# A change to a kernel

A Trainium2 kernel in raw Bass. Each change is traced through the code before it is run; then its result is given, and at the end why.

## The inputs

The reference program's inputs, by name, type and shape:

~~~text
x: float32 [6250, 64]
src: int32 [206250]
dst: int32 [206250]
edge_attr_48: float32 [206250, 48]
edge_type_3: int32 [206250]
L0_gnn_u: float32 [1, 16]
L0_gnn_W1: float32 [112, 256]
L0_gnn_b1: float32 [256]
L0_gnn_W2: float32 [256, 64]
L0_gnn_b2: float32 [64]
L1_gnn_W: float32 [128, 64]
L1_gnn_b: float32 [64]
L2_gnn_W_att: float32 [64, 512]
L2_gnn_att_src: float32 [8, 64]
L2_gnn_att_dst: float32 [8, 64]
L2_gnn_bias_att: float32 [64]
L2_gnn_W1: float32 [64, 128]
L2_gnn_b1: float32 [128]
L2_gnn_W2: float32 [128, 64]
L2_gnn_b2: float32 [64]
L2_gnn_ln1_g: float32 [64]
L2_gnn_ln1_b: float32 [64]
L2_gnn_ln2_g: float32 [64]
L2_gnn_ln2_b: float32 [64]
L3_gnn_W_rel: float32 [3, 64, 64]
L3_gnn_W_self: float32 [64, 64]
L3_gnn_b_self: float32 [64]
~~~

## The kernel

This version passes the check below. Parts that the changes do not touch are left out, as marked.

~~~python
import concourse.bass as bass
from concourse import mybir
from contextlib import ExitStack
f32, i32, bf16 = mybir.dt.float32, mybir.dt.int32, mybir.dt.bfloat16
ALU = mybir.AluOpType
ACT = mybir.ActivationFunctionType
X = mybir.AxisListType.X
P = 128
D = 64
FE = 48
HEADS = 8
HD = HEADS * D
HALF = 26
NACC = 4
JB = 7
# ... lines 16 to 39 left out
class Chain:
    KINDS = ("c", "hw", "sw") + tuple(f"side{n}{t}" for n in range(4) for t in ("", "hw"))
    UNIT = {k: 1 if k == "c" or k[-1].isdigit() else 16 for k in KINDS}
    def __init__(self, nc, ctx, name, loops=0):
        self.nc, self.ctx, self.name = nc, ctx, name
        self.loops, self.steps, self.prev = loops, [], None
    def prepare(self):
        used = {s[2] for s in self.steps} | ({"c", "pace"} if self.loops else set())
        self.sem = {k: self.ctx.enter_context(self.nc.semaphore(f"{self.name}_{k}")) for k in sorted(used)}
# ... lines 49 to 54 left out
    def add(self, engine, fn, kind="c", n=1, join=False):
        self.steps.append((engine, fn, kind, n, join))
    def beside(self, engine, fn, dma=0, lane=0, join=False):
# ... lines 58 to 64 left out
        before = "c"
# ... lines 66 to 108 left out
def build(nc, x, src, dst, edge_attr, edge_type, w0a, b0a, w0b, b0b, w1, b1, watt, att_s, att_d, batt, wf1, bf1, wf2,
# ... lines 110 to 161 left out
    with top:
        def sb(name, shape, dt=f32, ctx=top):
            return ctx.enter_context(nc.sbuf_tensor(name, shape, dt))
        def sem(name, into=None):
            if into is None:
                return top.enter_context(nc.semaphore(name))
            into.append(nc.alloc_semaphore(name))
            return into[-1]
# ... lines 170 to 172 left out
        banks = top.enter_context(nc.psum_tensor("banks", [P, 8, 512], f32))
        ps = [banks[:, b, :] for b in range(8)]
# ... lines 175 to 182 left out
        part_no = sb("partition_number", [P, 1])
# ... lines 184 to 192 left out
        def bc(ap, shape):
            return ap.to_broadcast(shape)
# ... lines 195 to 243 left out
        def tiles(bank, n, w=D):
# ... lines 245 to 299 left out
        def loads(e, i):
            a = node_rows(e, xs, x) + load_runs(e, src_i, src) + load_runs(e, dst_i, dst)
            a.append(e.dma_start(src0[:, 0:TF], src[0:P * TF].rearrange("(p t) -> p t", t=TF)))
            col = src.unsqueeze(1)
            with nc.allow_non_contiguous_dma(reason="one column of indices"):
                a.append(e.dma_start(src0[0:REST, TF:T], col[P * TF:E, :]))
# ... lines 306 to 318 left out
        def constants(e, i):
            e.iota(iota[:, :], [[1, P]], base=0, channel_multiplier=0, allow_small_or_imprecise_dtypes=True)
            e.iota(part_no[:, :], [[0, 1]], base=0, channel_multiplier=1, allow_small_or_imprecise_dtypes=True)
# ... lines 322 to 330 left out
        def same_a(e, i):
            e.tensor_tensor(same[:, 1:T], dst_i[:, 1:T], dst_i[:, 0:T - 1], ALU.is_equal)
            e.tensor_tensor(same[:, 0:1], dst_i[:, 0:1], prev_d[:, :], ALU.is_equal)
# ... lines 334 to 340 left out
        ch.add(V, lambda e, i: e.tensor_tensor(prevf[:, :], edge_f[:, 1:2], edge_f[:, 2:3], ALU.is_equal))
# ... lines 342 to 355 left out
        both = sb("both", [P, J, D + FE], f32, nd)
        part = sb("part", [P, J, D], f32, nd)
        cum = sb("cum", [P, P], f32, nd)
        before = sb("before", [P, 1], f32, nd)
# ... lines 360 to 406 left out
        def ends(e, i):
# ... lines 408 to 410 left out
            e.scalar_tensor_tensor(block1[0:HI, :], bc(part_no[0:HI, 0:1], [HI, HEADS]), float(HEADS), iota[0:HI, 0:HEADS],
# ... lines 412 to 417 left out
        def over_128(e, i):
            e.tensor_scalar(endtile_i[0:HI, :], endtile_i[0:HI, :], 7, None, ALU.logical_shift_right)
            return e.tensor_scalar(num4_i[0:HI, :], cnt4[0:HI, :], float(P - 1), None, ALU.add)
# ... lines 421 to 432 left out
        def padding(e, i):
            e.scalar_tensor_tensor(pad4[0:HI, :], num4[0:HI, :], float(P), cnt4[0:HI, :], ALU.mult, ALU.subtract)
# ... lines 435 to 443 left out
        def quad_rows(e, i):
            e.reciprocal(rdeg[:, :], rdeg[:, :])
            e.scalar_tensor_tensor(node4[0:HI, :].rearrange("p (b d) -> p b d", d=BN),
                                   bc(thru4[0:HI, :].unsqueeze(2), [HI, NC4, BN]), float(BN),
# ... lines 448 to 455 left out
        def quad_hots(e, i):
            e.tensor_tensor(hot_hi[0:HI, 0, :, :], bc(ps[7][0:HI, 0:KW4].unsqueeze(1), [HI, NC4, KW4]),
                            bc(thru4_f[0:HI, 0, :].unsqueeze(2), [HI, NC4, KW4]), ALU.is_equal)
            return e.tensor_tensor(hot_lo[0:HI, :, :], bc(ps[7][0:HI, 0:P].unsqueeze(1), [HI, NC4, P]),
                                   bc(thru4_f[0:HI, 1, :].unsqueeze(2), [HI, NC4, P]), ALU.is_equal)
# ... lines 461 to 490 left out
        def quad_first(e, i):
            e.tensor_scalar(base4[:, :], ps[5][:, 0:KW4], float(BN), None, ALU.mult)
            e.tensor_scalar(k4[:, :], iota[:, 0:KW4], float(P), part_no[:, 0:1], ALU.mult, ALU.add)
            return e.tensor_copy(skip4[:, :], ps[5][:, KW4:2 * KW4])
        tail0.add(V, quad_first)
        tail0.add(V, lambda e, i: e.scalar_tensor_tensor(skip4[:, :], k4[:, :], float(P), skip4[:, :], ALU.mult,
                                                         ALU.subtract))
        tail0.add(V, lambda e, i: e.tensor_scalar(first4_i[:, :], skip4[:, :], float(EP), None, ALU.min))
# ... lines 499 to 501 left out
        tail0.add(V, lambda e, i: e.tensor_scalar(row4_i[:, :], row4_f[:, :], -float(BN), None, ALU.add))
        tail0.prepare()
        with ExitStack() as ctx:
# ... lines 505 to 557 left out
            with nc.Block() as block:
# ... lines 559 to 655 left out
                def _(e):
# ... lines 657 to 676 left out
                    e.scalar_tensor_tensor(dig_j, dig_p, -float(J), src_z, ALU.mult, ALU.add).then_inc(s_digits, 1)
# ... lines 678 to 685 left out
                    for a in range(ZA):
                        e.scalar_tensor_tensor(dig_v[:, :, :, a], dig_a, float(a), dig_p, ALU.is_equal, ALU.mult)
                    e.scalar_tensor_tensor(dig_v[:, :, :, ZA], dig_a, -float(ZB), dig_j, ALU.mult, ALU.add)\
# ... lines 689 to 701 left out
                    def spread(hh, h, m):
# ... lines 703 to 707 left out
                        e.tensor_tensor(place0[b], bc(ps[7][:, 0:P].unsqueeze(1), [P, ZA, P]),
                                        bc(dig[h][:, m, 0:ZA].unsqueeze(2), [P, ZA, P]), ALU.is_equal)
                        for n, t in enumerate((pack[h][:, HS + m, :], left0[0][:, m, :], left0[1][:, m, :])):
                            last = e.scalar_tensor_tensor(spread0[b][n], bc(ps[7][:, 0:ZB].unsqueeze(2), [P, ZB, W0]),
                                                          dig[h][:, m, ZA:ZA + 1], bc(t.unsqueeze(1), [P, ZB, W0]),
                                                          ALU.is_equal, ALU.mult)
                        last.then_inc(s_spread, 1)
                    with e.Fori(0, LOOPS) as i:
                        for h in range(2):
# ... lines 717 to 719 left out
                            for k, (lo, hi) in enumerate(GROUPS):
# ... lines 721 to 724 left out
                                for r in range(lo, hi):
                                    e.scalar_tensor_tensor(scr[4 * m + r - lo][:, :], ps[5][:, (r - lo) * P:(r - lo + 1) * P],
                                                           sfs[h][:, r:r + 1], lower[:, :], ALU.is_equal, ALU.mult,
                                                           accum_out=dups[h][:, r:r + 1])
                                e.tensor_tensor(eq[m][:, 0:n, :], ps[5][:, 0:n * P].rearrange("p (r j) -> p r j", j=P),
                                                bc(sfs[h][:, lo:hi].unsqueeze(2), [P, n, P]), ALU.is_equal)\
# ... lines 731 to 736 left out
                            e.tensor_scalar(dups[h][:, :], dups[h][:, :], 0.0, None, ALU.is_equal).then_inc(s_dup, 1)
# ... lines 738 to 1041 left out
        with ExitStack() as ctx:
# ... lines 1043 to 1059 left out
            colf = sb("columns", [P, HB], f32, ctx)
# ... lines 1061 to 1072 left out
            (s_ld, s_cols, s_split, s_unp, s_wt, s_code, s_hot, s_built, s_evac, s_prod, s_scan, s_post, s_postc, s_zero) = (
                sem(f"quad_{n}", retired4) for n in (
                    "loads", "columns", "parts", "unpacked", "window_t", "codes", "onehots", "built", "evacuated",
# ... lines 1076 to 1094 left out
            with nc.Block() as block:
# ... lines 1096 to 1132 left out
                def _(e):
# ... lines 1134 to 1142 left out
                    def unpack(w):
# ... lines 1144 to 1150 left out
                        e.tensor_scalar(w_out[:, :], w_node[:, :], float(BN) - 0.5, 512.0, ALU.is_gt, ALU.mult)\
# ... lines 1152 to 1154 left out
                        e.scalar_tensor_tensor(w_f[:, 1, :], w_i[:, 1, :], float(BN), w_node[:, :], ALU.mult, ALU.add)\
# ... lines 1156 to 1169 left out
                    def hots(i, s, q):
                        g = (2 * i + s) * NQD + q
                        e.wait_ge(s_built, g + 1)
                        for u in range(4):
                            n = 4 * q + u
                            e.tensor_scalar(hlo[slot(q)][:, u, :], cols[:, 0:P], code[s][:, 0, n:n + 1], None, ALU.is_equal)
                            last = e.tensor_scalar(hcd[slot(q)][:, u, :], cols[:, :], code[s][:, 1, n:n + 1], None,
                                                   ALU.is_equal)
# ... lines 1178 to 1191 left out
                    def turn(e, i, s):
                        if real(i, s, 0):
                            e.wait_ge(s_code, 2 * i + s + 1)
                            for q in range(NQD - 1):
                                hots(i, s, q)
                                if q == 1:
                                    e.wait_ge(s_gsum, 2 * i + s + 1)
                                    e.tensor_tensor(gnode[s][:, :, :], bc(node_t[s][:, :].unsqueeze(2), [P, GP, BN]),
                                                    bc(iota[:, 0:BN].unsqueeze(1), [P, GP, BN]), ALU.is_equal)\
# ... lines 1201 to 1400 left out
        with ExitStack() as ctx:
# ... lines 1402 to 1459 left out
            (s_w, s_att, s_wlog, s_tr, s_ht, s_asd, s_pk, s_hx, s_const, s_thru, s_rows, s_cnt, s_idx,
# ... lines 1461 to 1466 left out
            (s_w1, s_copy, s_mean, s_pt, s_ptc, s_dense, s_x, s_sq, s_var, s_root, s_h, s_eps) = (
# ... lines 1468 to 1478 left out
            with nc.Block() as block:
# ... lines 1480 to 1542 left out
                def _(e):
# ... lines 1544 to 1568 left out
                    def product(c):
# ... lines 1570 to 1578 left out
                        last.then_inc(s_dense, 1)
                    def turn_h(c):
# ... lines 1581 to 1583 left out
                        for k, (a, b) in enumerate(PARTS):
                            if c:
                                e.wait_ge(s_ht, 2 * (c - 1) + k + 1)
# ... lines 1587 to 1589 left out
                    def logits(c):
# ... lines 1591 to 1595 left out
                        for k, (a, b) in enumerate(PARTS):
                            e.wait_ge(s_ht, 2 * c + k + 1)
# ... lines 1598 to 1617 left out
                    for w in range(KW):
# ... lines 1619 to 1621 left out
                        elif w == 0:
                            e.wait_ge(s_ht, 2 * NCH)
# ... lines 1624 to 1628 left out
                def _(e):
# ... lines 1630 to 1648 left out
                    def copy_pair(c):
                        if c:
                            e.wait_ge(s_dense, c)
# ... lines 1652 to 1658 left out
                    def copy_h(c):
                        if c:
                            e.wait_ge(s_log2, c)
                        for k, (a, b) in enumerate(PARTS):
                            e.wait_ge(s_tr, 2 * c + k + 1)
                            e.copy(ht[:, a * P:b * P], ps[2 + k][0:D, 0:(b - a) * P]).then_inc(s_ht, 1)
# ... lines 1665 to 1701 left out
                def _(e):
# ... lines 1703 to 1718 left out
                    e.tensor_scalar(blk16[:, :], blk[:, :], float(BD), None, ALU.mult).then_inc(s_cnt, 1)
                    e.tensor_scalar(blk_i[:, :], blk[:, :], float(NB - 1), None, ALU.min).then_inc(s_cnt, 1)
                    e.wait_ge(s_cnt, KW + 1)
                    e.tensor_scalar(start_i[:, :], tile_f[:, :], float(P), float(EP), ALU.mult, ALU.min).then_inc(s_cnt, 1)
                    e.tensor_scalar(tile_i[:, :], tile_f[:, :], float(T - 1), None, ALU.min).then_inc(s_cnt, 1)
# ... lines 1724 to 1729 left out
                    e.tensor_scalar(list_f[:, 0:KW], where_i[:, 0, :], float(ROW), None, ALU.mult).then_inc(s_place, 1)
# ... lines 1731 to 1735 left out
                    e.scalar_tensor_tensor(gcnt[:, :], gcnt[:, :], float(QUAD), gidx[:, :], ALU.add, ALU.add)\
                     .then_inc(s_gate, 1)
                    e.wait_ge(s_gate, NG2 + 1)
                    e.tensor_scalar(gate_i[:, :], gcnt[:, :], float(QUAD), None, ALU.max).then_inc(s_gate, 1)
# ... lines 1740 to 1753 left out
                    for r in range(GROUP):
                        e.tensor_scalar(eqh[r][:, :], heads, prow[:, 0, r:r + 1], None, ALU.is_equal).then_inc(s_sel, 1)
                        e.tensor_scalar(eqd[r][:, :], digit[0], prow[:, SPLITS, r:r + 1], None, ALU.is_equal)\
                         .then_inc(s_sel, 1)
                    for n in range(1, SPLITS):
                        e.wait_ge(s_sel, 2 * GROUP + (n - 1) * GROUP)
                        for r in range(GROUP):
                            e.scalar_tensor_tensor(eqh[r][:, :], heads, prow[:, n, r:r + 1], eqh[r][:, :], ALU.is_equal,
                                                   ALU.add).then_inc(s_sel, 1)
                    for r in range(GROUP):
                        e.scalar_tensor_tensor(eqd[r][:, :], digit[1], prow[:, SPLITS + 1, r:r + 1], eqd[r][:, :],
                                               ALU.is_equal, ALU.add).then_inc(s_sel, 1)
# ... lines 1766 to 1772 left out
                    def centre(c):
                        e.wait_ge(s_dense, c + 1)
# ... lines 1775 to 1854 left out
        with ExitStack() as ctx:
# ... lines 1856 to 1899 left out
            with nc.Block() as block:
# ... lines 1901 to 2031 left out
                def _(e):
# ... lines 2033 to 2125 left out
                    for v, (g, q) in enumerate(UNITS):
                        e.tensor_scalar(at_i[0:BP, v:v + 1], klast[0:BP, g:g + 1], float(BD // UD), float(q), ALU.mult,
# ... lines 2128 to 2163 left out
        with ExitStack() as ctx:
# ... lines 2165 to 2181 left out
            with nc.Block() as block:
# ... lines 2183 to 2208 left out
                def _(e):
# ... lines 2210 to 2216 left out
                    def weights(v):
# ... lines 2218 to 2221 left out
                        e.tensor_scalar(den[v % 2][0:BP, :], den[v % 2][0:BP, :], 1e-16, float(HEADS), ALU.add, ALU.mult)\
# ... lines 2223 to 2253 left out
                    e.scalar_tensor_tensor(src_i[:, :], typ[:, :], float(NP), src_i[:, :], ALU.mult, ALU.add)
# ... lines 2255 to 2304 left out
        with ExitStack() as ctx:
# ... lines 2306 to 2316 left out
            rel = [sb(f"relations{k}", [P, 3, JB, D], f32, ctx) for k in range(2)]
# ... lines 2318 to 2322 left out
            s_rel = [sem(f"relations_stored{k}") for k in range(2)]
            (s_c1, s_q1, s_g1, s_r1, s_n1, s_x1, s_xb, s_xt, s_xc, s_up, s_hid, s_down, s_c2, s_q2, s_g2, s_r2, s_n2,
             s_c3, s_q3, s_r3, s_h, s_ht, s_hc, s_mul, s_ev, s_w3, s_v1, s_v2, s_v3) = (sem(f"nodes_{n}") for n in (
                "att_centred", "att_squared", "att_gained", "att_root", "att_scaled", "x1", "x1_and_bias", "x1_turned",
                "x1_t_copied", "hidden", "hidden_relu", "ffn", "ffn_centred", "ffn_squared", "ffn_gained", "ffn_root",
                "ffn_added", "x_centred", "x_squared", "x_root", "h", "h_turned", "h_t_copied", "relations",
# ... lines 2329 to 2336 left out
            with nc.Block() as block:
                @block.sync
                def _(e):
# ... lines 2340 to 2343 left out
                    for c in range(NCH):
                        e.wait_ge(s_ev, 2 * NR * (c + 1))
                        for r in range(3):
                            e.dma_start(per_node(y3_d[r * NP:(r + 1) * NP, :])[:, span(c), :], rel[c % 2][:, r, :, :])\
                             .then_inc(s_rel[c % 2], 16)
                    e.wait_ge(s_w3, 32)
                    for k in range(2):
                        e.wait_ge(s_rel[k], 48 * ((NCH + 1 - k) // 2))
# ... lines 2352 to 2449 left out
                def _(e):
# ... lines 2451 to 2472 left out
                    def copy_h(c):
                        for k, (a, b) in enumerate(PARTS):
                            e.wait_ge(s_ht, 2 * c + k + 1)
# ... lines 2476 to 2478 left out
                    def relations_out(c, k):
# ... lines 2480 to 2483 left out
                        if k == 0 and c > 1:
                            e.wait_ge(s_rel[c % 2], 48 * (c // 2))
# ... lines 2486 to 2508 left out
                            square(s_c3, 3 * (t - 2) + 3, hs, 2, t - 2, s_q3, s_v3, 0)
                        if t >= 3:
                            relations_out(t - 3, 2)
                            relations_out(t - 3, 3)
                @block.tensor
                def _(e):
                    def turn_x1(c):
                        e.wait_ge(s_x1, c + 1)
                        for k, (a, b) in enumerate(PARTS):
                            if c:
                                e.wait_ge(s_xc, 2 * (c - 1) + k + 1)
                            if c > 2:
                                e.wait_ge(s_hc, 2 * (c - 3) + k + 1)
                            for j in range(a, b):
                                last = e.transpose(ps[k][0:D, (j - a) * P:(j - a + 1) * P], x1[:, c * JB + j, :], ident[:, :])
                            last.then_inc(s_xt, 1)
                    def up(c):
                        for k, (a, b) in enumerate(PARTS):
                            e.wait_ge(s_xc, 2 * c + k + 1)
                            if c:
                                e.wait_ge(s_hid, 2 * (c - 1) + k + 1)
                            e.matmul(ps[2 + k][:, 0:(b - a) * P], wf1_s[:, :], xt[:, a * P:b * P], start=True, stop=True)\
                             .then_inc(s_up, 1)
                    def down(c):
                        if c:
                            e.wait_ge(s_c2, 3 * (c - 1) + 1)
                        for k, (a, b) in enumerate(PARTS):
                            e.wait_ge(s_hid, 2 * c + k + 1)
                            for j in range(a, b):
                                last = e.matmul(ps[4][:, j * D:(j + 1) * D], hid[:, j * P:(j + 1) * P], wf2_s[:, :],
                                                start=True, stop=True)
                        last.then_inc(s_down, 1)
                    def turn_h(c):
                        e.wait_ge(s_h, c + 1)
                        for k, (a, b) in enumerate(PARTS):
                            e.wait_ge(s_xc, 2 * min(c + 2, NCH - 1) + k + 1)
                            if c:
                                e.wait_ge(s_hc, 2 * (c - 1) + k + 1)
                            for j in range(a, b):
                                last = e.transpose(ps[k][0:D, (j - a) * P:(j - a + 1) * P], hs[:, c * JB + j, :], ident[:, :])
                            last.then_inc(s_ht, 1)
                    def relate(c, k):
                        a, b = ROUNDS3[k]
                        n = NR * c + k
                        e.wait_ge(s_hc, 2 * c + (1 if b <= PARTS[0][1] else 2))
                        if n > 2:
                            e.wait_ge(s_ev, 2 * (n - 2))
                        for j in range(a, b):
                            last = e.matmul(ps[5 + n % 3][:, (j - a) * 4 * D:(j - a + 1) * 4 * D], ht[:, j * P:(j + 1) * P],
                                            w3_s[:, :], start=True, stop=True)
                        last.then_inc(s_mul, 1)
                    e.wait_ge(s_w3, 32)
                    for t in range(1, NCH + 3):
                        if t < NCH + 1:
                            turn_x1(t - 1)
                            up(t - 1)
                            down(t - 1)
                        if t >= 3:
                            turn_h(t - 3)
                            for k in range(NR):
                                relate(t - 3, k)
        with ExitStack() as ctx:
            ND = 5
            NGA = HALF - ND
            LP = T // (2 * HALF)
            NDT = 2 * LP * ND
            SLOTS = HALF + 1
            NJ = J // JB
            WJ = JB * D
            WR = 3 * D
            PAIRS = [(0, 2), (2, 4), (4, ND)]
            NPR = len(PAIRS)
            NPART = 3
            CB = [(c, min(c + P, NDT)) for c in range(0, NDT, P)]
            g = [sb(f"rows_l3_{h}", [P, HALF, D], f32, ctx) for h in range(2)]
            keep, sums = (sb(n, [P, D, SLOTS], f32, ctx) for n in ("same_by_feature", "sums_by_feature"))
            parts3 = sb("h_parts", [P, NPART, J * D], bf16, ctx)
            w3_s = sb("w3_again", [D, 4 * D], f32, ctx)
            dig = sb("dense_digits", [P, 5, NDT], f32, ctx)
            dig_i = sb("dense_digits_i", [P, NDT], i32, ctx)
# ... lines 2589 to 2595 stand in the diff
            spent = [0]
            def borrow(n):
                spent[0] += n
                return spare[:, spent[0] - n:spent[0]]
            prod = [borrow(WJ).rearrange("p (j f) -> p j f", f=D) for b in range(2)]
            hrow = borrow(ND * D).rearrange("p (m f) -> p m f", f=D)
# ... lines 2602 to 2616 stand in the diff
                k = h - n
                return i + k // 2, k % 2
            def real(i, h):
                return not isinstance(i, int) or 0 <= 2 * i + h < 2 * LP
            def sweep(turn, after):
                def run_all(e):
                    for h in range(2):
                        turn(e, 0, h)
                    with e.Fori(0, LP - 2) as i:
                        for h in range(2):
                            turn(e, i + 1, h)
                    for h in range(2):
                        turn(e, LP - 1, h)
                    for h in range(after):
                        turn(e, LP, h)
                return run_all
            def bank_t(k):
                return ps[6][0:D, k * 2 * P:(k + 1) * 2 * P] if k < 2 else ps[7][0:D, 2 * WR:2 * WR + P]
            with nc.Block() as block:
                @block.scalar
                def _(e):
                    def stage_index(hh, h):
                        e.copy(idx[h][:, :], src_i[:, bass.ds(hh * HALF, HALF)]).then_inc(s_idx, 1)
                    def body(i, h, more):
                        hh = i * 2 + h
                        e.wait_ge(s_rows[h], i * 16 * NGA + 16 * NGA)
                        e.wait_ge(s_dense, hh * NPR + NPR)
                        e.wait_ge(s_scan, hh + 1)
                        e.copy(turned[:, :, 0], sums[:, :, HALF])
                        e.copy(turned[:, :, 1:SLOTS], g[h][:, :, :].rearrange("p r f -> p f r"))
                        e.copy(keep[:, :, 1:SLOTS], bc(same[:, bass.ds(hh * HALF, HALF)].unsqueeze(1), [P, D, HALF]))\
                         .then_inc(s_turned, 1)
                        if more:
                            e.wait_ge(s_turned, hh + 1)
                            stage_index(hh + 2, h)
                        e.wait_ge(s_scan, hh + 2)
                        e.wait_ge(s_st[h], i * 16 + 16)
                        e.copy(run[h][:, :, :], sums[:, :, 1:SLOTS].rearrange("p f r -> p r f")).then_inc(s_back, 1)
                    e.sem_inc(s_back, 1)
                    for h in range(2):
                        stage_index(h, h)
                    with e.Fori(0, LP - 1) as i:
                        for h in range(2):
                            body(i, h, True)
                    for h in range(2):
                        body(LP - 1, h, False)
                @block.gpsimd
                def _(e):
                    with e.Fori(0, LP) as i:
                        for h in range(2):
                            hh = i * 2 + h
                            e.wait_ge(s_idx, hh + 1)
                            e.sem_inc(s_pace, 1)
                            for r in range(NGA):
                                e.indirect_dma_start(g[h][:, r, :], None, y3_d,
                                                     bass.IndirectOffsetOnAxis(ap=idx[h][:, r:r + 1], axis=0))\
                                 .then_inc(s_rows[h], 16)
                @block.sync
                def _(e):
                    for h in range(2):
                        e.dma_start(per_edge(run_d)[:, h:h + 1, :], xs[:, 0:1, :]).then_inc(s_st[h], 16)
                    e.dma_start(w3_s[:, :], w3).then_inc(s_w3, 16)
                    e.wait_ge(s_codec, len(CB))
                    for a, b in CB:
                        e.dma_start(srct_d[a * P:b * P].rearrange("(t p) -> t p", p=P), code_t[0:b - a, a:a + P])\
                         .then_inc(s_codest, 16)
                    e.wait_ge(s_codest, 16 * len(CB))
                    def load(i, h):
                        e.dma_start(rowb[h][:, :], srct_d[bass.ds(count(i, h) * ND * P, ND * P)].partition_broadcast(P))\
                         .then_inc(s_code_row[h], 16)
                    def store(i, h):
                        e.wait_ge(s_back, count(i, h) + 2)
                        e.dma_start(per_edge(run_d)[:, bass.ds(count(i, h) * HALF, HALF), :], run[h][:, :, :])\
                         .then_inc(s_st[h], 16)
                    def load_ahead(i, h):
                        e.wait_ge(s_hot, count(i, h) * NJ + NJ)
                        load(i + 1, h)
                    for h in range(2):
                        load(0, h)
                    for h in range(2):
                        e.wait_ge(s_st[h], 16)
                    load_ahead(0, 0)
                    with e.Fori(0, LP - 2) as i:
                        load_ahead(i, 1)
                        store(i, 0)
                        load_ahead(i + 1, 0)
                        store(i, 1)
                    load_ahead(LP - 2, 1)
                    for i in (LP - 2, LP - 1):
                        for h in range(2):
                            store(i, h)
                    for h in range(2):
                        e.wait_ge(s_st[h], 16 * (LP + 1))
                @block.vector
                def _(e):
                    e.memset(sums[:, :, HALF:SLOTS], 0.0)
                    e.memset(keep[:, :, 0:1], 0.0).then_inc(s_scan, 1)
                    e.sem_inc(s_masked, 2)
                    e.sem_inc(s_hrow, 2)
                    e.sem_inc(s_htc, NPR)
                    def digits():
                        row, typ, p, j1, code = (dig[:, n, :] for n in range(5))
                        e.tensor_copy(row.rearrange("p (h r) -> p h r", r=ND),
                                      src_i[:, :].rearrange("p (h r) -> p h r", r=HALF)[:, :, NGA:HALF]).then_inc(s_dig, 1)
                        e.wait_ge(s_dig, 1)
                        e.tensor_scalar(typ, row, NP - 0.5, None, ALU.is_gt)
                        e.tensor_scalar(p, row, 2 * NP - 0.5, None, ALU.is_gt).then_inc(s_dig, 1)
                        e.wait_ge(s_dig, 2)
                        e.tensor_tensor(typ, typ, p, ALU.add).then_inc(s_dig, 1)
                        e.wait_ge(s_dig, 3)
                        e.scalar_tensor_tensor(row, typ, -float(NP), row, ALU.mult, ALU.add).then_inc(s_dig, 1)
                        e.wait_ge(s_dig, 4)
                        e.tensor_scalar(dig_i[:, :], row, 21400.0, None, ALU.mult).then_inc(s_dig, 1)
                        e.wait_ge(s_dig, 5)
                        e.tensor_scalar(dig_i[:, :], dig_i[:, :], 20, None, ALU.logical_shift_right).then_inc(s_dig, 1)
                        e.wait_ge(s_dig, 6)
                        e.tensor_copy(p, dig_i[:, :]).then_inc(s_dig, 1)
                        e.wait_ge(s_dig, 7)
                        e.scalar_tensor_tensor(row, p, -float(J), row, ALU.mult, ALU.add).then_inc(s_dig, 1)
                        e.wait_ge(s_dig, 8)
                        e.tensor_scalar(dig_i[:, :], row, 9363.0, None, ALU.mult).then_inc(s_dig, 1)
                        e.wait_ge(s_dig, 9)
                        e.tensor_scalar(dig_i[:, :], dig_i[:, :], 16, None, ALU.logical_shift_right).then_inc(s_dig, 1)
                        e.wait_ge(s_dig, 10)
                        e.tensor_copy(j1, dig_i[:, :]).then_inc(s_dig, 1)
                        e.wait_ge(s_dig, 11)
# ... lines 2743 to 2749 stand in the diff
                    def split():
                        for n in range(NPART):
                            if n:
                                e.wait_ge(s_parts, 2 * n)
                            e.tensor_copy(parts3[:, n, :], hs[:, :, :].rearrange("p j f -> p (j f)")).then_inc(s_parts, 1)
                            if n < NPART - 1:
                                e.wait_ge(s_parts, 2 * n + 1)
                                flat = hs[:, :, :].rearrange("p j f -> p (j f)")
                                e.tensor_tensor(flat, flat, parts3[:, n, :], ALU.subtract).then_inc(s_parts, 1)
                    def masks():
                        e.wait_ge(s_dig, 12)
                        e.tensor_tensor(mask_j[:, :].rearrange("p (t j) -> p t j", j=JB),
                                        bc(iota[:, 0:JB].unsqueeze(1), [P, NDT, JB]),
                                        bc(dig[:, 0, :].unsqueeze(2), [P, NDT, JB]), ALU.is_equal)
                        e.tensor_tensor(mask_r[:, :].rearrange("p (t r) -> p t r", r=3),
                                        bc(iota[:, 0:3].unsqueeze(1), [P, NDT, 3]),
                                        bc(dig[:, 1, :].unsqueeze(2), [P, NDT, 3]), ALU.is_equal).then_inc(s_mask, 1)
                    def link_and_bias():
                        e.tensor_scalar(link[:, :, :], link[:, :, :], linkf[:, 0:1], None, ALU.is_equal)
                        e.tensor_tensor(own[:, :, :], own[:, :, :], bc(b3_s[:, :].unsqueeze(1), [P, J, D]), ALU.add)
                    def onehots(i, h, lo, hi):
                        if lo == 0:
                            e.wait_ge(s_code_row[h], i * 16 + 16)
# ... lines 2773 to 2779 stand in the diff
                        k = [m < hi for lo, hi in PAIRS].index(True)
                        e.wait_ge(s_tile, t + 1)
                        e.wait_ge(s_hrow, t + 1)
                        e.tensor_tensor(prod[b][:, :, :], ps[4 + b][:, 0:WJ].rearrange("p (j f) -> p j f", f=D),
                                        bc(mask_j[:, bass.ds(t * JB, JB)].unsqueeze(2), [P, JB, D]), ALU.mult)\
                         .then_inc(s_masked, 1)
                        e.wait_ge(s_masked, t + 3)
                        e.wait_ge(s_ht, count(i, h) * NPR + k + 1)
                        e.tensor_reduce(hrow[:, m, :], prod[b][:, :, :].rearrange("p j f -> p f j"), X, ALU.add)\
                         .then_inc(s_hrow, 1)
                    def turned_rows(i, h, k):
                        n, w = count(i, h) * NPR + k, PAIRS[k][1] - PAIRS[k][0]
                        e.wait_ge(s_ht, n + NPR + 1)
                        e.wait_ge(s_rel, n + 1)
                        e.tensor_copy(hrow_t[k][:, 0:w * P], bank_t(k)[:, 0:w * P]).then_inc(s_htc, 1)
                    def relation(i, h, k):
                        (lo, hi), n = PAIRS[k], count(i, h) * NPR + k
                        w = hi - lo
                        e.wait_ge(s_rel, n + NPR + 1)
                        if not isinstance(n, int) or n:
                            e.wait_ge(s_dense, n)
                        e.tensor_tensor(prod_r[:, 0:w, :, :],
                                        ps[7][:, 0:w * WR].rearrange("p (m r f) -> p m r f", r=3, f=D),
                                        bc(mask_r[:, bass.ds((count(i, h) * ND + lo) * 3, w * 3)]
                                           .rearrange("p (m r) -> p m r", r=3).unsqueeze(3), [P, w, 3, D]), ALU.mult)\
                         .then_inc(s_relm, 1)
                        e.wait_ge(s_relm, n + 1)
                        if k == 0 and (not isinstance(i, int) or i):
                            e.wait_ge(s_turned, count(i, h) - 1)
                        e.tensor_reduce(g[h][:, NGA + lo:NGA + hi, :],
                                        prod_r[:, 0:w, :, :].rearrange("p m r f -> p m f r"), X, ALU.add).then_inc(s_dense, 1)
                    def scan(i, h):
                        hh = count(i, h)
                        e.wait_ge(s_turned, hh + 1)
                        e.wait_ge(s_back, hh + 1)
                        e.tensor_tensor_scan(sums[:, :, :].rearrange("p f r -> p (f r)"),
                                             keep[:, :, :].rearrange("p f r -> p (f r)"),
                                             turned[:, :, :].rearrange("p f r -> p (f r)"), 0.0, ALU.mult, ALU.add)\
                         .then_inc(s_scan, 1)
                    def turn(e, i, h):
                        last, here, then = before(i, h), real(i, h), before(i, h, -1)
                        if real(*before(i, h, 2)):
                            scan(*before(i, h, 2))
                        if here:
                            select(i, h, 0)
                        if real(*last):
                            relation(*last, 1)
                            turned_rows(*last, 2)
                        if here:
                            if real(*then):
                                onehots(*then, 0, 2)
                            select(i, h, 1)
                        if real(*last):
                            relation(*last, 2)
                        if here:
                            if real(*then):
                                onehots(*then, 2, 4)
                            select(i, h, 2)
                            turned_rows(i, h, 0)
                            if real(*then):
                                onehots(*then, 4, 6)
                            select(i, h, 3)
                            relation(i, h, 0)
                            if real(*then):
                                onehots(*then, 6, NJ)
                            select(i, h, 4)
                            turned_rows(i, h, 1)
                        if isinstance(i, int) and i == LP - 1 and h == 0:
# ... lines 2848 to 2853 stand in the diff
                    sweep(turn, 2)(e)
                @block.tensor
                def _(e):
                    e.sem_inc(s_ht, NPR)
                    e.sem_inc(s_rel, NPR)
                    e.wait_ge(s_dig, 12)
                    for a, b in CB:
                        last = e.transpose(ps[4][0:b - a, a:a + P], dig[:, 4, a:b], ident[:, :])
                    last.then_inc(s_code, 1)
                    e.wait_ge(s_codec, len(CB))
                    e.wait_ge(s_parts, 2 * NPART - 1)
                    e.wait_ge(s_w3, 16)
                    def tile(i, h, m):
                        t, b = count(i, h) * ND + m, (h + m) % 2
                        if m == 0:
                            e.wait_ge(s_hot, count(i, h) * NJ + NJ)
                        e.wait_ge(s_masked, t + 1)
                        for k in range(NJ):
                            for n in range(NPART):
                                last = e.matmul(ps[4 + b][:, 0:WJ], hot[h][:, k, m * P:(m + 1) * P],
                                                parts3[:, n, k * WJ:(k + 1) * WJ], start=(k == 0 and n == 0),
                                                stop=(k == NJ - 1 and n == NPART - 1))
                        last.then_inc(s_tile, 1)
                    def turn_rows(i, h, k):
                        (lo, hi), n = PAIRS[k], count(i, h) * NPR + k
                        e.wait_ge(s_hrow, count(i, h) * ND + hi + 2)
                        e.wait_ge(s_htc, n + 1)
                        for m in range(lo, hi):
                            last = e.matmul(bank_t(k)[:, (m - lo) * P:(m - lo + 1) * P], hrow[:, m, :], ident[:, :], start=True,
                                            stop=True)
                        last.then_inc(s_ht, 1)
                    def relate(i, h, k):
                        (lo, hi), n = PAIRS[k], count(i, h) * NPR + k
                        e.wait_ge(s_htc, n + NPR + 1)
                        if not isinstance(n, int) or n:
                            e.wait_ge(s_relm, n)
                        for m in range(lo, hi):
                            last = e.matmul(ps[7][:, (m - lo) * WR:(m - lo + 1) * WR], hrow_t[k][:, (m - lo) * P:(m - lo + 1) * P],
                                            w3_s[:, 0:WR], start=True, stop=True)
                        last.then_inc(s_rel, 1)
                    def turn(e, i, h):
                        last, here = before(i, h), real(i, h)
                        if here:
                            tile(i, h, 0)
                        if real(*last):
                            turn_rows(*last, 2)
                            relate(*last, 1)
                        if here:
                            tile(i, h, 1)
                        if real(*last):
                            relate(*last, 2)
                        if here:
                            tile(i, h, 2)
                            turn_rows(i, h, 0)
                            tile(i, h, 3)
                            relate(i, h, 0)
                            tile(i, h, 4)
                            turn_rows(i, h, 1)
                    sweep(turn, 1)(e)
            retire(l3_sems)
        with ExitStack() as ctx:
            res = sb("rel_sum", [P, J, D], f32, ctx)
            NCH = J // JB
            wide = [P, JB, D]
            s_row = [sem(f"nodes3_rows{c}") for c in range(NCH)]
            s_carry, s_keep, s_add, s_both, s_done, s_out = (sem(f"nodes3_{n}") for n in (
                "carried", "masked", "carry_added", "own_added", "summed", "stored"))
            def span(c):
                return slice(c * JB, (c + 1) * JB)
            with nc.Block() as block:
                @block.gpsimd
                def _(e):
                    for j in range(J):
                        e.indirect_dma_start(res[:, j, :], None, run_d,
                                             bass.IndirectOffsetOnAxis(ap=last_i[:, j:j + 1], axis=0))\
                         .then_inc(s_row[j // JB], 16)
                @block.tensor
                def _(e):
                    for c in range(NCH):
                        for j in range(JB):
# ... lines 2934 to 2994 left out
~~~

## The check

Each version is built for the chip and then run in the instruction-level simulator with its race detector on. The run must end, and the outputs must be finite and agree with the reference within bounds. A version can fail by a data race, a semaphore race, a deadlock, NaN or inf, wrong values, a read of memory that it has not written, or a refusal by the build. The simulator fills memory that was never written with NaN and refuses most reads of bytes that still belong to an earlier tile. The race detector takes semaphore waits and drains, with what follows from them, as order. Queue order serves between TensorE's matmuls and transposes, except in the row-tile case below; on another engine it does not order a compute instruction's write after an earlier compute instruction's read, whatever the distance. It also counts as data races, when nothing orders them, two engines on one PSUM bank and 32-partition quadrant, reads included; two matmuls from different row tiles of one tiling mode into one bank and quadrant; and two Pool instructions in which different Q7 cores both read or both write the same 16 partitions, the cores being counted from each operand's start partition. A wait on an engine's compute instruction covers its earlier compute instructions. Most reads of SBUF or PSUM bytes last written under another tensor's name are refused, padding included.

## Change 1, to the kernel above

~~~diff
--- before.py
+++ after.py
@@ -2589,7 +2589,6 @@
             code_t = sb("dense_codes_t", [P, len(CB) * P], f32, ctx)
             rowb = [sb(f"dense_code_rows{h}", [P, ND * P], f32, ctx) for h in range(2)]
             hot = [sb(f"dense_onehot{h}", [P, NJ, ND * P], bf16, ctx) for h in range(2)]
-            col = sb("dense_columns", [P, NJ], f32, ctx)
             mask_j = sb("dense_mask_j", [P, NDT * JB], f32, ctx)
             mask_r = sb("dense_mask_r", [P, NDT * 3], f32, ctx)
             spare = hs[:, :, :].rearrange("p j f -> p (j f)")
@@ -2602,15 +2601,16 @@
             hrow_t = [borrow(2 * P)[0:D, :] for k in range(NPR)]
             prod_r = borrow(2 * WR).rearrange("p (m r f) -> p m r f", r=3, f=D)
             turned = banks[:, 0:4, :].rearrange("p b c -> p (b c)")[:, 0:D * SLOTS].rearrange("p (f s) -> p f s", f=D)
+            col = ps[3][:, 512 - NJ:512]
             l3_sems = []
             s_rows = [sem(f"l3_rows{h}", l3_sems) for h in range(2)]
             s_st = [sem(f"l3_store{h}", l3_sems) for h in range(2)]
             s_code_row = [sem(f"l3_code_rows{h}", l3_sems) for h in range(2)]
             (s_idx, s_pace, s_turned, s_scan, s_back, s_dig, s_parts, s_code, s_codec, s_codest, s_mask, s_w3, s_hot, s_tile,
-             s_masked, s_hrow, s_ht, s_htc, s_rel, s_relm, s_dense) = (sem(f"l3_{n}", l3_sems) for n in (
+             s_masked, s_hrow, s_ht, s_htc, s_rel, s_relm, s_dense, s_col) = (sem(f"l3_{n}", l3_sems) for n in (
                 "staged", "pace", "turned", "scanned", "turned_back", "digits", "parts", "codes_turned", "codes_copied",
                 "codes_stored", "masks", "weights", "onehots", "tiles", "tiles_masked", "h_rows", "h_rows_turned",
-                "h_rows_t_copied", "relations", "relations_masked", "dense_rows"))
+                "h_rows_t_copied", "relations", "relations_masked", "dense_rows", "columns"))
             def count(i, h):
                 return i * 2 + h
             def before(i, h, n=1):
@@ -2743,7 +2743,7 @@
                         e.scalar_tensor_tensor(code, j1, float(P), p, ALU.mult, ALU.add)
                         e.scalar_tensor_tensor(row, j1, -float(JB), row, ALU.mult, ALU.add).then_inc(s_dig, 1)
                         for k in range(NJ):
-                            e.tensor_scalar(col[:, k:k + 1], part_no[:, :], float(k * P), None, ALU.add)
+                            e.tensor_scalar(col[:, k:k + 1], part_no[:, :], float(k * P), None, ALU.add).then_inc(s_col, 1)
                         e.wait_ge(s_code, 1)
                         for a, b in CB:
                             e.tensor_copy(code_t[0:b - a, a:a + P], ps[4][0:b - a, a:a + P]).then_inc(s_codec, 1)
@@ -2773,7 +2773,7 @@
                             if not isinstance(i, int) or i:
                                 e.wait_ge(s_tile, (count(i, h) - 1) * ND)
                         for k in range(lo, hi):
-                            e.tensor_scalar(hot[h][:, k, :], rowb[h][:, :], col[:, k:k + 1], None, ALU.is_equal)\
+                            e.tensor_tensor(hot[h][:, k, :], rowb[h][:, :], bc(col[:, k:k + 1], [P, ND * P]), ALU.is_equal)\
                              .then_inc(s_hot, 1)
                     def select(i, h, m):
                         t, b = count(i, h) * ND + m, (h + m) % 2
@@ -2848,6 +2848,7 @@
                             link_and_bias()
                     digits()
                     split()
+                    e.wait_ge(s_col, NJ)
                     onehots(0, 0, 0, NJ)
                     masks()
                     e.wait_ge(s_mask, 1)
~~~

### Trace

1. The diff, hunk by hunk.
- Hunk 1 removes the SBUF tensor `dense_columns`, [P, NJ] f32.
- Hunk 2 defines `col = ps[3][:, 512 - NJ:512]`, the last NJ columns of PSUM bank 3, all 128 partitions, under the tensor `banks`. It also adds the semaphore `s_col`.
- Hunk 3 makes each of the NJ VectorE writes of `col` in `digits` increment `s_col` by 1.
- Hunk 4 replaces the pointer-scalar compare in `onehots` with a `tensor_tensor` whose second input is `col[:, k:k + 1]` broadcast to [P, ND * P] = [128, 640].
- Hunk 5 adds `e.wait_ge(s_col, NJ)` before the first `onehots`.

2. Semaphore names. The tuple held 21 names and 21 strings; both now hold 22, and `s_col` pairs with "columns". It is raised NJ times by VectorE alone and waited once at the full count NJ, outside any loop, so only one set of increments meets that wait. It sits in `l3_sems` and goes through `retire(l3_sems)` with the others.

3. Does `col` overlap `turned` in bytes? `turned` is banks 0 to 3 flattened, elements 0 to D * SLOTS = 64 * 27 = 1728. Bank 3 starts at element 1536, so `turned` holds its columns 0 to 191, features 56 (from slot 24) to 63. J is left out; the multiplier 21400 / 2^20 ≈ 1/49 points to J = 49 and NJ = 7, so `col` is columns 505 to 511. The bytes are disjoint, but the bank is shared on all four quadrants.

4. Legality of the new operands. The write is f32, a 4-byte dtype, which the Trainium skill, PSUM — Partial Sum Buffer, allows for VectorE writes. The same page permits one PSUM tensor input per VectorE instruction: `rowb[h]` is in SBUF, `col` is the only PSUM input, and the output `hot[h]` is SBUF. A broadcast PSUM input to `tensor_tensor` also appears in `quad_hots`. The values compared, `part_no + k * 128` against the code rows, are unchanged.

5. Who writes `col` before the first read? `digits` writes every column under `banks`, and `e.wait_ge(s_col, NJ)` orders those writes before `onehots(0, 0, 0, NJ)` and all later calls. In this block TensorE writes only banks 4 to 7 (`ps[4]`, `ps[4 + b]`, `bank_t`, `ps[7]`), so no matmul touches bank 3. The join with the previous block's use of `ps[2 + k]` lies at the block boundary; the verdict does not rest on it.

6. Does ScalarE touch bank 3 while `digits` writes `col`? The first ScalarE access is in `body(0, 0)`, after `s_dense >= 3`. That count comes from `relation(0, 0, 2)` on VectorE, far after `digits`, and a wait on an engine's compute instruction covers its earlier compute instructions. Ordered.

7. Does ScalarE touch bank 3 while `onehots` reads `col`? Write hh = 2i + h. `body` for hh waits `s_rows[h]`, `s_dense >= 3 hh + 3` and `s_scan >= hh + 1`, then writes `turned[:, :, 0]` and `turned[:, :, 1:SLOTS]`; both reach bank 3 (feature 57, slot 0 is element 1539).
- hh = 0: `s_dense` reaches 1 in turn 0, and 2 and 3 in turn 1 through `relation(*last, 1)` and `relation(*last, 2)`. `s_scan` is already 1 from the memset. The next VectorE instructions in turn 1 are `onehots(*then, 2, 4)` for hh = 2, then `(4, 6)` and `(6, NJ)`, which all read bank 3.
- Their waits: with lo = 2, 4, 6 the `if lo == 0` waits are skipped. Between them stand `s_tile`, `s_hrow`, `s_masked`, `s_ht`, `s_rel`, `s_dense`, `s_relm`, none raised by ScalarE.
- The one ScalarE wait in that stretch is in `relation(i, h, 0)`: `s_turned >= count - 1`, skipped for i = 0, h = 1. The first wait that covers the hh = 0 copies is `s_turned >= 1` in `scan(0, 0)` at the start of turn 2.
- In the other direction, ScalarE's waits cover VectorE only up to `relation(0, 0, 2)`. So reads k = 2 to 6 and the ScalarE writes are unordered both ways.

8. A middle trip, turn hh = 10. `relation(*last, 2)` brings `s_dense` to 30 and frees `body` for hh = 9. `relation(i, h, 0)` waits `s_turned >= 9`, which covers the copies up to hh = 8 only. The same overlap recurs. In the last real turn `then` is not real, so no `onehots` runs there.

9. How does the check treat it? It counts two engines on one bank and quadrant as a data race, reads included. The PSUM page states that disjoint columns of one bank and quadrant collide as well. With `col` in SBUF, the only VectorE access to bank 3 was `scan`, held by `s_turned` and `s_scan`.

10. Remaining places. The waits on `rowb` and `hot` and the `s_hot` counts are unchanged, one increment per k. SBUF use shrinks, and no wait cycle is added.

11. Weighing. Build, initialisation and semaphore counts close. The fault left is the bank 3 pair of step 7: ScalarE's write of `turned` for hh = 0 against VectorE's `onehots` reads in turn 1. It has no ordering on any schedule and arises before any output is compared. The forecast is a data race reported as a PSUM bank conflict.

Verdict before the run: it fails with a data race (chance of passing: 4 in 100).

### Result

The version failed with a data race.

~~~text
PsumBankConflict: PSUM bank conflict (core 0): Activation WRITE(banks) and the earlier DVE READ(banks) both use PSUM bank 3, partitions 0-31, and nothing orders them: the earlier instruction is DVE instruction #14670 and engine Activation is only synchronized with DVE instructions through #14668.
Prior Instruction I-22233 : DVE TensorTensor out=[dt.bfloat16@dense_onehot0_set+1920:[[4480, 128], [1, 640]]] in=[dt.float32@dense_code_rows0_set:[[640, 128], [1, 640]], dt.float32@banks_set+2044:[[4096, 128], [0, 640]]] op=AluOpType.is_equal  update:S[l3_onehots]++1
Current Instruction I-21779 : ACT TensorCopy wait:S[l3_scanned]>=R[Activation_tmp_21776] out=[dt.float32@banks_set:[[4096, 128], [27, 64]]] in=[dt.float32@sums_by_feature_set+26:[[1728, 128], [27, 64]]] 
~~~

## Trying a fix

Step 7 found this fault. DVE #14670 is `onehots` with k = 3: 1920 = 3 * 640, and 2044 = 1536 + 505 + 3 in `banks`. I-21779 is the copy to `turned[:, :, 0]`; `s_dense` covers only up to #14668. ScalarE must also wait for that turn's last `onehots`.

~~~diff
--- before.py
+++ after.py
@@ -2642,4 +2642,6 @@
                         e.wait_ge(s_rows[h], i * 16 * NGA + 16 * NGA)
                         e.wait_ge(s_dense, hh * NPR + NPR)
+                        if more:
+                            e.wait_ge(s_hot, hh * NJ + 3 * NJ)
                         e.wait_ge(s_scan, hh + 1)
                         e.copy(turned[:, :, 0], sums[:, :, HALF])
~~~

The count (hh + 3) * NJ ends the one-hots of turn hh + 1; the next reads of `col` follow `scan`, which waits for `s_turned`. `more` holds up to hh = 2 * LP - 3, so the last wait asks for 2 * LP * NJ, the final count. The new risk is a deadlock, but those one-hots need only ScalarE's copies up to hh - 1 and a load issued before the store of hh - 1. A left-out use of bank 3 remains a small risk. Chance of passing: 90 in 100.

The patched version passed the check.

The run confirms that the added wait on `s_hot` orders the pair and brings neither a deadlock nor a second fault; the patched version was not run on a chip. The patch cures the fault and keeps `col` in bank 3. It gives up the overlap of ScalarE's copies with that turn's one-hots. "ScalarE must also wait" is too strong: a wait of VectorE on `s_turned` before its later one-hots would also order the pair.

## Why change 1 failed

The rule comes from the check and from the Trainium skill, PSUM — Partial Sum Buffer: two engines on one bank and quadrant at once collide, even at disjoint columns. Before the change `col` lay in SBUF, and `s_turned` and `s_scan` ordered VectorE's only use of bank 3, in `scan`. By that page a chip would be harmed whenever the two overlap in time, with an error status or wrong reads; it found a write that collides only with a read landed intact (not run).

The trace in hindsight. Step 7 decided it, resting on step 3's shared bank.

Step 3 inferred NJ = 7 from a multiplier, J being left out. The message confirms it: the pitch 4480 is 7 * 640. Step 5 left the join with the previous block open, and the patched version, which keeps `col` in bank 3, passed with no fault there. Step 4's operands were accepted by the build, and the outputs of the patched version agreed with the reference. The message does not name the trip; turn 1 fits `hot[0]`, so it is likely the first overlap. The trace named no second fault, and the run of the patched version showed none.

To carry over. When a small table moves from SBUF into spare columns of a PSUM bank, list every other engine that touches that bank in the same 32-partition quadrants, including through views that span several banks, and test each new access against each of theirs for an ordering in one direction or the other. Disjoint columns give no protection; disjoint quadrants do.
